# A change to a kernel

A Trainium2 kernel in raw Bass. Each change is traced through the code before it is run; then its result is given, and at the end why.

## The inputs

From the reference program:

~~~python
kernel_name = 'mk_adj_ffn_d1_adj_r2_7d1583'
~~~

The reference program's inputs, by name, type and shape:

~~~text
x: float32 [2048, 256]
adj: int32 [2048, 2048]
nodemask: int32 [2048]
L0_gnn_h_target: float32 [2048, 256]
L0_gnn_ln1_scale: float32 [256]
L0_gnn_ln1_bias: float32 [256]
L0_gnn_Wq: float32 [256, 256]
L0_gnn_bq: float32 [256]
L0_gnn_Wk: float32 [256, 256]
L0_gnn_bk: float32 [256]
L0_gnn_Wv: float32 [256, 256]
L0_gnn_bv: float32 [256]
L0_gnn_Wo: float32 [256, 256]
L0_gnn_bo: float32 [256]
L0_gnn_ln2_scale: float32 [256]
L0_gnn_ln2_bias: float32 [256]
L0_gnn_W1: float32 [256, 1024]
L0_gnn_W2: float32 [1024, 256]
L0_ffn_gate_w: float32 [8, 256]
L0_ffn_w1: float32 [8, 256, 1024]
L0_ffn_b1: float32 [8, 1024]
L0_ffn_w2: float32 [8, 1024, 256]
L0_ffn_b2: float32 [8, 256]
~~~

## The kernel

This version passes the check below. Parts that the changes do not touch are left out, as marked.

~~~python
from contextlib import ExitStack
import concourse.bass as bass
import concourse.mybir as mybir
F32 = mybir.dt.float32
F16 = mybir.dt.float16
BF16 = mybir.dt.bfloat16
I32 = mybir.dt.int32
ALU = mybir.AluOpType
ACT = mybir.ActivationFunctionType
AX_X = mybir.AxisListType.X
P = 128
EPS = 1e-5
BIG = 1e30
AHEAD_QK = 3
RING = 4
UNITS = 16
def evacuated_by(k, g):
    return "act" if g in (0, 2) or (g == 1 and k % 2 == 0) else "dve"
def evac_count(engine, it, k, g):
    pair = {"act": 5, "dve": 3}[engine]
    within = sum(evacuated_by(kk, gg) == engine
                 for kk in range(k % 2 + 1) for gg in range(4) if (kk, gg) <= (k % 2, g))
    return it * (pair * UNITS // 2) + (k // 2) * pair + within
def wait(eng, sem, value):
    if not isinstance(value, int) or value > 0:
        eng.wait_ge(sem, value)
def peeled(eng, n):
    def run(body):
        body(0)
        with eng.Fori(1, n) as i:
            body(i)
    return run
def hold(eng, sem, value, passed):
    wait(eng, sem, value)
    eng.sem_inc(passed, 1)
def build(nc, x, adj, nodemask, h_target, ln1_scale, ln1_bias, Wq, bq, Wk, bk, Wv, bv, Wo, bo,
          ln2_scale, ln2_bias, W1, W2, gate_w, w1, b1, w2, b2, out):
    N, D = x.shape
    H, HD = 8, D // 8
    NT = N // P
    ND = D // P
    F = W1.shape[1]
    NF = F // P
    E, NFE = w1.shape[0], w1.shape[2] // P
    CAP = -(-5 * N // (4 * E))
    SLOTS = E * CAP
    ROWS = [P, P, CAP - 2 * P]
    NG = 4
    GT = NT // NG
    GW = GT * P
    ROUNDS = NT * H // UNITS
    HG = 4
    SCALE = 1.0 / float(HD) ** 0.5
    FAR = float(1 << 20)
    assert GW == 512 and NT == 16 and 4 * HD == P and UNITS == 2 * H
    slots_in = nc.dram_tensor("slots_in", (SLOTS, D), F32, kind="Internal").ap()
    slots_out = nc.dram_tensor("slots_out", (SLOTS, D), F32, kind="Internal").ap()
    with ExitStack() as ctx:
        def sb(name, shape, dt=F32):
            return ctx.enter_context(nc.sbuf_tensor(name, shape, dt))
        def sem(name):
            return ctx.enter_context(nc.semaphore(name))
        ps = ctx.enter_context(nc.psum_tensor("ps", [P, 8, 512], F32))
# ... lines 64 to 67 left out
        work = sb("work", [P, 12800])
        wqkvo = sb("wqkvo", [P, 4, ND, D])
        w1_sb = sb("w1_sb", [P, ND, F])
        adj_sb = sb("adj_sb", [P, N], I32)
        mask_sb = [sb(f"mask{i}", [P, N], BF16) for i in range(2)]
# ... lines 73 to 75 left out
        before = sb("before", [P, P])
# ... lines 77 to 89 left out
        tmpa = sb("tmpa", [P, 2 * NT])
        tmpb = sb("tmpb", [P, 2 * NT])
        vare = sb("vare", [P, 2 * NT])
        sdev = sb("sdev", [P, 2 * NT])
        rstd = sb("rstd", [P, 2 * NT])
        least = sb("least", [P, 2, UNITS])
        rowsum = sb("rowsum", [P, UNITS])
        rinv = sb("rinv", [P, 2, H])
        def view(arena, at, words, dt=F32):
            a = arena[:, at:at + words]
            return a if dt == F32 else a.bitcast(dt)
        kst = view(keys_q_arena, 0, 8192, F16).rearrange("p (h n) -> p h n", h=H)
        qst = view(keys_q_arena, 8192, 8192, F16).rearrange("p (h n) -> p h n", h=H)
        hsT = view(work, 0, 1024).rearrange("p (k n) -> p k n", k=ND)
        htT = view(work, 1024, 1024).rearrange("p (k n) -> p k n", k=ND)
        q_f = view(work, 2048, 1024).rearrange("p (k n) -> p k n", k=ND)
        k_f = view(work, 3072, 1024).rearrange("p (k n) -> p k n", k=ND)
        split = [view(work, 4096 + 2048 * i, 2048, F16).rearrange("p (k n) -> p k n", k=ND)
                 for i in range(4)]
        logits = [view(work, 2048 * i, 2048) for i in range(RING)]
# ... lines 110 to 134 left out
        b2_row = [view(keys_q_arena, 11392 + 256 * i, 256) for i in range(2)]
        b1_e = [view(keys_q_arena, 11904 + 8 * i, 8) for i in range(2)]
        got = [xn, ht]
        x_in = [sem(f"x_in{g}") for g in range(NG)]
        ht_in = [sem(f"ht_in{g}") for g in range(NG)]
        w_in, small_in, zero_done = map(sem, ("w_in", "small_in", "zero_done"))
        consts, gp_step, adj_zeroed = map(sem, ("consts", "gp_step", "adj_zeroed"))
        ln_step, sqrt_done = sem("ln_step"), sem("sqrt_done")
        prep_dve, prep_pe = sem("prep_dve"), sem("prep_pe")
        x_scaled, norm_x_step = sem("x_scaled"), sem("norm_x_step")
        hs_ready, ht_ready, norm_t_step = sem("hs_ready"), sem("ht_ready"), sem("norm_t_step")
        htT_psum, hsT_psum, htT_out, hsT_out = map(sem, ("htT_psum", "hsT_psum", "htT_out", "hsT_out"))
        q_psum, k_psum, v_psum, q_out, k_out, v_out = map(
            sem, ("q_psum", "k_psum", "v_psum", "q_out", "k_out", "v_out"))
        split_step, split_done, stacked = sem("split_step"), sem("split_done"), sem("stacked")
        adj_in, mask_ready, mask_used = sem("adj_in"), sem("mask_ready"), sem("mask_used")
        scores, masked = sem("scores"), sem("masked")
        exp_done, turned = sem("exp_done"), sem("turned")
        pool_passed, dve_passed = sem("pool_passed"), sem("dve_passed")
        evac = {"act": sem("evac_act"), "dve": sem("evac_dve")}
        pv_done, part_out, folded = sem("pv_done"), sem("part_out"), sem("folded")
        rinv_done, ctx_ready = sem("rinv_done"), sem("ctx_ready")
        w2_in, x2_in = sem("w2_in"), sem("x2_in")
        cx_copied, cxT_psum, cxT_out, wo_psum, ffn_step, u_ready = map(
            sem, ("cx_copied", "cxT_psum", "cxT_out", "wo_psum", "ffn_step", "u_ready"))
        uT_psum, uT_out, h_psum, h_out, y_psum, xn3_ready = map(
# ... lines 161 to 171 left out
        def moments(v, n, st, base):
            m, a, b, ve, r = mean[:, 0:n], tmpa[:, 0:n], tmpb[:, 0:n], vare[:, 0:n], rstd[:, 0:n]
            v.tensor_tensor(m, st[:, :, 1], st[:, :, 4], ALU.add).then_inc(ln_step, 1)
            v.tensor_tensor(a, st[:, :, 1], st[:, :, 4], ALU.subtract).then_inc(ln_step, 1)
            v.tensor_tensor(b, st[:, :, 2], st[:, :, 5], ALU.add).then_inc(ln_step, 1)
            v.wait_ge(ln_step, base + 3)
            v.tensor_scalar(m, m, 0.5, None, ALU.mult).then_inc(ln_step, 1)
            v.scalar_tensor_tensor(out=ve, in0=a, scalar=0.25, in1=a, op0=ALU.mult, op1=ALU.mult).then_inc(ln_step, 1)
            v.wait_ge(ln_step, base + 5)
            v.scalar_tensor_tensor(out=a, in0=b, scalar=1.0 / D, in1=ve, op0=ALU.mult, op1=ALU.add).then_inc(ln_step, 1)
            v.wait_ge(ln_step, base + 6)
            v.tensor_scalar(ve, a, EPS, None, ALU.add).then_inc(ln_step, 1)
        def inverse_root(v, n, base, root_sem, root_count):
            a, ve, r = tmpa[:, 0:n], vare[:, 0:n], rstd[:, 0:n]
            v.wait_ge(root_sem, root_count)
            v.reciprocal(r, sdev[:, 0:n]).then_inc(ln_step, 1)
            v.wait_ge(ln_step, base + 8)
            v.tensor_tensor(a, r, r, ALU.mult).then_inc(ln_step, 1)
            v.wait_ge(ln_step, base + 9)
            v.tensor_tensor(a, a, ve, ALU.mult).then_inc(ln_step, 1)
            v.wait_ge(ln_step, base + 10)
            v.tensor_scalar(a, a, -0.5, 1.5, ALU.mult, ALU.add).then_inc(ln_step, 1)
            v.wait_ge(ln_step, base + 11)
            v.tensor_tensor(r, r, a, ALU.mult).then_inc(ln_step, 1)
            v.wait_ge(ln_step, base + 12)
        LN_STEPS = 12
        LN_BEFORE = 32 + LN_STEPS + 16 + LN_STEPS
        LN_CHUNK = 2 * (GT + LN_STEPS)
        DVE_CHUNK = 4 + 4 + 3 + 2 + 4
        def rounds(eng, body):
            body(0, True, False)
            with eng.Fori(1, ROUNDS - 1) as it:
                body(it, False, False)
            body(ROUNDS - 1, False, True)
        block = ctx.enter_context(nc.Block())
        @block.sync
        def _(sp):
            for dst, src, s in ((ht, h_target, ht_in), (xn, x, x_in)):
                for g in range(NG):
                    sp.dma_start(dst[:, g * GT:(g + 1) * GT, :],
                                 src[g * GW:(g + 1) * GW, :].rearrange("(j p) d -> p j d", p=P)).then_inc(s[g], 16)
            sp.dma_start(nm_i[:, :], nodemask.rearrange("(t p) -> t p", p=P)).then_inc(small_in, 16)
            sp.dma_start(gw_rows[:, :], gate_w[:, :]).then_inc(small_in, 16)
            sp.dma_start(b1_rows[:, :], b1.rearrange("e (f p) -> (e f) p", p=P)).then_inc(small_in, 16)
            for i, r in enumerate((bq, bk)):
                sp.dma_start(cols[:, i, :], r.rearrange("(c p) -> p c", p=P), allow_slow_non_contiguous=True).then_inc(small_in, 16)
            for i, r in enumerate((ln1_scale, ln1_bias, bv, bo, ln2_scale, ln2_bias)):
                sp.dma_start(rows_sb[:, i, :], r.partition_broadcast(P)).then_inc(small_in, 16)
            for i, w in enumerate((Wq, Wk, Wv, Wo)):
                sp.dma_start(wqkvo[:, i, :, :], w.rearrange("(k p) n -> p k n", p=P)).then_inc(w_in, 16)
            sp.wait_ge(adj_zeroed, 1)
            zeros = slots_in.rearrange("(p r) d -> p (r d)", p=P)
            for at in range(0, SLOTS * D // P, N // 2):
                sp.dma_start(zeros[:, at:at + N // 2], adj_sb[:, 0:N // 2].bitcast(F32)).then_inc(zero_done, 16)
            with sp.Fori(0, NG) as g:
                sp.wait_ge(split_done, 2 * g + 2)
                for dst, parts in ((qst, (0, 0, 1, 1)), (kst, (2, 3, 2, 3))):
                    for hq in range(4):
                        for slot, part in enumerate(parts):
                            sp.dma_start(
                                dst[HD * slot:HD * (slot + 1), hq:H:4, bass.ds(g * GW, GW)],
                                split[part][HD * hq:HD * (hq + 1), :, bass.ds(g * GW, GW)]).then_inc(stacked, 16)
            sp.wait_ge(htT_psum, NG)
            sp.wait_ge(hsT_psum, NG)
            sp.dma_start(w1_sb[:, :, :], W1.rearrange("(k p) n -> p k n", p=P)).then_inc(w2_in, 16)
            sp.wait_ge(zero_done, 16 * (SLOTS * D // P // (N // 2)))
            sp.dma_start(adj_sb[:, :], adj[0:P, :]).then_inc(adj_in, 16)
            with sp.Fori(1, NT) as t:
                sp.wait_ge(mask_ready, t)
                sp.dma_start(adj_sb[:, :], adj[bass.ds(t * P, P), :]).then_inc(adj_in, 16)
            sp.wait_ge(ctx_ready, NT)
            sp.dma_start(x2[:, :, :], x.rearrange("(t p) d -> p t d", p=P)).then_inc(x2_in, 16)
            sp.dma_start(w2_sb[:, :, :], W2.rearrange("(k p) n -> p k n", p=P)).then_inc(w2_in, 16)
            sp.wait_ge(routed, 1)
            def load_expert(e, i):
                sp.dma_start(ew1[i], w1[bass.ds(e, 1), :, :].rearrange("e (k p) f -> p (e k) f", p=P)).then_inc(ew_in[i], 16)
                sp.dma_start(ew2[i], w2[bass.ds(e, 1), :, :].rearrange("e (k p) f -> p (e k) f", p=P)).then_inc(ew_in[i], 16)
                sp.dma_start(b2_row[i], b2[bass.ds(e, 1), :].rearrange("e d -> (e d)").partition_broadcast(P)).then_inc(b2_in[i], 16)
                sp.dma_start(xin[i][:, 0:2, :],
                             slots_in[bass.ds(e * CAP, 2 * P), :].rearrange("(j p) d -> p j d", p=P)).then_inc(xin_in[i], 16)
                sp.dma_start(xin[i][0:ROWS[2], 2, :],
                             slots_in[bass.ds(e * CAP + 2 * P, ROWS[2]), :]).then_inc(xin_in[i], 16)
            sp.wait_ge(scattered, 16 * 2 * NT)
            load_expert(0, 0)
            load_expert(1, 1)
            with sp.Fori(1, E // 2) as pair:
                for i in range(2):
                    sp.wait_ge(eo_psum, 2 * pair + i - 1)
                    sp.wait_ge(eo_out, 2 * pair + i - 1)
                    load_expert(pair * 2 + i, i)
            with sp.Fori(0, NG) as g:
                sp.wait_ge(mixed, GT * g + GT)
                sp.dma_start(out[bass.ds(g * GW, GW), :].rearrange("(j p) d -> p j d", p=P),
                             x2[:, bass.ds(g * GT, GT), :]).then_inc(stored, 16)
            sp.wait_ge(stored, 16 * NG)
        @block.gpsimd
        def _(pool):
            pool.memset(adj_sb[:, 0:N // 2], 0).then_inc(adj_zeroed, 1)
            pool.memset(ident[:, :], 0.0).then_inc(gp_step, 1)
            pool.memset(fold[:, :], 0.0).then_inc(gp_step, 1)
            pool.memset(before[:, :], 1.0).then_inc(gp_step, 1)
            pool.memset(lower[:, :, :], 1.0).then_inc(gp_step, 1)
            pool.memset(ones[:, :], 1.0).then_inc(consts, 1)
            pool.iota(first_slot[:, :], [[CAP, E]], base=0, channel_multiplier=0,
                      allow_small_or_imprecise_dtypes=True).then_inc(consts, 1)
            pool.wait_ge(gp_step, 4)
            pool.affine_select(out=ident[:, :], in_=ident[:, :], compare_op=ALU.not_equal, fill=1.0,
                               base=0, pattern=[[-1, P]], channel_multiplier=1).then_inc(consts, 1)
            pool.affine_select(out=before[:, :], in_=before[:, :], compare_op=ALU.is_gt, fill=0.0,
                               base=0, pattern=[[1, P]], channel_multiplier=-1).then_inc(consts, 1)
            pool.affine_select(out=lower[:, :, :], in_=lower[:, :, :], compare_op=ALU.is_gt, fill=0.0,
                               base=0, pattern=[[1, E], [-1, E]], channel_multiplier=0).then_inc(consts, 1)
            for j in range(P // HD):
                pool.affine_select(out=fold[:, :], in_=fold[:, :], compare_op=ALU.not_equal, fill=1.0,
                                   base=-HD * j, pattern=[[-1, HD]], channel_multiplier=1).then_inc(gp_step, 1)
                pool.wait_ge(gp_step, 5 + j)
            pool.wait_ge(small_in, 16 * 11)
            pool.wait_ge(prep_dve, 3)
            @peeled(pool, NG)
            def _(g):
                hold(pool, x_scaled, GT * g + GT, pool_passed)
                src = xn[:, bass.ds(g * GT, GT), :]
                pool.tensor_tensor(src, src, rows_sb[:, 0, :].unsqueeze(1).broadcast_to((P, GT, D)), ALU.mult)\
                    .then_inc(norm_x_step, 1)
                hold(pool, norm_x_step, 2 * g + 1, pool_passed)
                pool.tensor_tensor(src, src, rows_sb[:, 1, :].unsqueeze(1).broadcast_to((P, GT, D)), ALU.add)\
                    .then_inc(norm_x_step, 1)
                pool.wait_ge(norm_x_step, 2 * g + 2)
                hold(pool, hsT_psum, g, pool_passed)
                pool.tensor_tensor(hs_c[:, :, :], src,
                                   nmask[:, bass.ds(g * GT, GT)].unsqueeze(2).broadcast_to((P, GT, D)), ALU.mult)\
                    .then_inc(hs_ready, 1)
            for m in range(2):
                pool.wait_ge(adj_in, 16 * (m + 1))
                pool.tensor_scalar(mask_sb[m][:, :], adj_sb[:, :], 0.0, BIG, ALU.is_equal, ALU.mult).then_inc(mask_ready, 1)
            with pool.Fori(1, NT // 2) as pair:
                for m in range(2):
                    pool.wait_ge(adj_in, 32 * pair + 16 * m + 16)
                    hold(pool, mask_used, 2 * pair + m - 1, pool_passed)
                    pool.tensor_scalar(mask_sb[m][:, :], adj_sb[:, :], 0.0, BIG, ALU.is_equal, ALU.mult)\
                        .then_inc(mask_ready, 1)
            @peeled(pool, NG)
            def _(c):
                pool.wait_ge(ctx_ready, NT)
                hold(pool, cxT_psum, c, pool_passed)
                pool.tensor_copy(cx_c, xn[:, bass.ds(c * GT, GT), :]).then_inc(cx_copied, 1)
# ... lines 318 to 331 left out
        def _(act):
# ... lines 333 to 337 left out
            with act.Fori(0, NG) as g:
# ... lines 339 to 343 left out
                for c in range(ND):
                    act.activation(q_f[:, c, :], ps[:, 4 + c, :], ACT.Identity, bias=cols[:, 2, c:c + 1],
                                   scale=-SCALE).then_inc(q_out, 1)
                act.wait_ge(k_psum, g + 1)
                for c in range(ND):
                    act.activation(k_f[:, c, :], ps[:, 6 + c, :], ACT.Identity, bias=cols[:, 1, c:c + 1])\
                        .then_inc(k_out, 1)
            def exponentials(it, k):
                n, s = it * UNITS + k, k % UNITS
                wait(act, masked, 2 * n + 2)
                if s % H == 0:
                    wait(act, ctx_ready, it * 2 + k // H - 1)
                act.activation(logits[s % RING], logits[s % RING], ACT.Exp, bias=least[:, 1, s:s + 1], scale=-1.0,
                               accum_out=rowsum[:, s:s + 1]).then_inc(exp_done, 1)
            def copy_out(it, k, g):
                n = it * UNITS + k
                if g == 0:
                    wait(act, pv_done, n - 1)
                wait(act, turned, 4 * n + g + 1)
                act.activation(probsT[k % 2][:, g * 512:(g + 1) * 512], ps[:, 4 + g % 2, :], ACT.Copy)\
                   .then_inc(evac["act"], 1)
            def partial_contexts(it, k):
                G = it * (UNITS // HG) + (k - 5) // HG
                wait(act, pv_done, G * HG + HG)
                wait(act, folded, G)
                act.activation(ctx_part, ps[:, 6, :], ACT.Copy).then_inc(part_out, 1)
            def act_round(it, first, last):
                for k in range(UNITS):
                    if k % HG == 1 and not (first and k < 5):
                        partial_contexts(it, k)
                    if not (last and k + 1 >= UNITS):
                        exponentials(it, k + 1)
                    for g in range(4):
                        if evacuated_by(k, g) == "act":
                            copy_out(it, k, g)
            exponentials(0, 0)
            rounds(act, act_round)
            partial_contexts(ROUNDS, 1)
            with act.Fori(0, NG) as c:
                act.wait_ge(cxT_psum, c + 1)
                act.activation(ctxT[:, :, :], ps[:, 0:2, :], ACT.Copy).then_inc(cxT_out, 1)
                act.wait_ge(ln_step, LN_BEFORE + c * LN_CHUNK + GT + 7)
# ... lines 386 to 395 left out
            act.wait_ge(route_step, 1)
            act.activation(small[1], small[0], ACT.Exp).then_inc(gate_exp, 1)
            with act.Fori(0, E // 2) as pair:
                for i in range(2):
                    act.wait_ge(xinT_psum, pair * 2 + i + 1)
                    act.activation(xinT[:, :, :], ps[:, 0:2, 0:CAP], ACT.Copy).then_inc(xinT_out, 1)
                    act.wait_ge(b1_ready, pair * 2 + i + 1)
                    for f in range(NFE):
                        act.wait_ge(eh_psum, (pair * 2 + i) * NFE + f + 1)
                        act.activation(ehid[i][:, f, :], ps[:, 2 + f % 4, 0:CAP], ACT.Gelu,
                                       bias=b1_e[i][:, f:f + 1]).then_inc(eh_out, 1)
                    act.wait_ge(eo_out, pair * 2 + i + 1)
                    act.dma_start(slots_out[bass.ds((pair * 2 + i) * CAP, 2 * P), :].rearrange("(j p) d -> p j d", p=P),
                                  eout[i][:, 0:2, :]).then_inc(eo_stored[i], 16)
# ... lines 410 to 412 left out
        def _(v):
            for first, rows_in, arrived in ((0, ht, ht_in), (NT, xn, x_in)):
                for t in range(NT):
                    if t % GT == 0:
                        v.wait_ge(arrived[t // GT], 16)
                    v.bn_stats(stats[:, first + t, :], rows_in[:, t, :]).then_inc(ln_step, 1)
            v.wait_ge(ln_step, 32)
            moments(v, 2 * NT, stats, 32)
            v.wait_ge(small_in, 16 * 11)
            v.tensor_scalar(nm_f[:, :], nm_i[:, :], 1.0, None, ALU.is_equal).then_inc(prep_dve, 1)
            v.tensor_scalar(cols[:, 2, :], cols[:, 0, :], -SCALE, None, ALU.mult).then_inc(prep_dve, 1)
            v.wait_ge(prep_pe, 1)
# ... lines 425 to 455 left out
            def _(g):
                t = ht[:, bass.ds(g * GT, GT), :]
                v.tensor_tensor(t, t, rows_sb[:, 0, :].unsqueeze(1).broadcast_to((P, GT, D)), ALU.mult).then_inc(norm_t_step, 1)
                v.wait_ge(norm_t_step, T0 + 3 * g + 1)
                v.tensor_tensor(t, t, rows_sb[:, 1, :].unsqueeze(1).broadcast_to((P, GT, D)), ALU.add).then_inc(norm_t_step, 1)
                v.wait_ge(norm_t_step, T0 + 3 * g + 2)
                v.tensor_tensor(t, t, nmask[:, bass.ds(g * GT, GT)].unsqueeze(2).broadcast_to((P, GT, D)), ALU.mult)\
                    .then_inc(norm_t_step, 1)
                v.wait_ge(norm_t_step, T0 + 3 * g + 3)
                hold(v, htT_psum, g, dve_passed)
                v.tensor_copy(ht_c[:, :, :], t).then_inc(ht_ready, 1)
                for src, hi, lo, done in ((q_f, split[0], split[1], q_out), (k_f, split[2], split[3], k_out)):
                    hold(v, done, ND * g + ND, dve_passed)
                    hi_g, lo_g = hi[:, :, bass.ds(g * GW, GW)], lo[:, :, bass.ds(g * GW, GW)]
                    v.tensor_copy(hi_g, src[:, :, :]).then_inc(split_step, 1)
                    v.wait_ge(split_step, 2 * g + (1 if done is q_out else 2))
                    v.tensor_tensor(lo_g, src[:, :, :], hi_g, ALU.subtract).then_inc(split_done, 1)
                for j in range(2):
                    v.wait_ge(v_psum, 2 * g + j + 1)
                    v.tensor_tensor(vals[:, bass.ds(g * GT + 2 * j, 2), :],
                                    ps[:, j, :].rearrange("p (j d) -> p j d", j=2),
                                    rows_sb[:, 2, :].unsqueeze(1).broadcast_to((P, 2, D)), ALU.add).then_inc(v_out, 1)
            def mask_and_reduce(it, k, half):
                n, s = it * UNITS + k, k % UNITS
                if half == 0:
                    wait(v, turned, 4 * (n - RING) + 4)
                    if s % H == 0:
                        wait(v, mask_ready, it * 2 + k // H + 1)
                else:
                    wait(v, masked, 2 * n + 1)
                hold(v, scores, 2 * n + half + 1, dve_passed)
                view3 = (lambda a: a[:, half * 1024:(half + 1) * 1024].rearrange("p (b n) -> p b n", b=2))
                v.tensor_tensor_reduce(
                    out=view3(logits[s % RING]), in0=ps[:, 2 * half:2 * half + 2, :],
                    in1=view3(mask_sb[s // H]), scale=1.0, scalar=3.0e38 if half == 0 else least[:, 0, s:s + 1],
                    op0=ALU.add, op1=ALU.min, accum_out=least[:, half, s:s + 1]).then_inc(masked, 1)
            def copy_out(it, k, g):
                n = it * UNITS + k
                wait(v, pv_done, n - 1)
                wait(v, turned, 4 * n + g + 1)
                v.tensor_copy(probsT[k % 2][:, g * 512:(g + 1) * 512], ps[:, 4 + g % 2, :]).then_inc(evac["dve"], 1)
            def normalise(it, k):
                t, par = it * 2 + (k - 11) // H, ((k - 11) // H) % 2
                wait(v, folded, 2 * t + 2)
                wait(v, exp_done, 8 * t + 8)
                v.reciprocal(rinv[:, par, :], rowsum[:, par * H:par * H + H]).then_inc(rinv_done, 1)
                wait(v, rinv_done, t + 1)
                dst = xn[:, bass.ds(t, 1), :] if not isinstance(t, int) else xn[:, t:t + 1, :]
                v.tensor_tensor(dst.rearrange("p a (h d) -> p (a h) d", h=H),
                                ps[:, 7, 0:D].rearrange("p (h d) -> p h d", h=H),
                                rinv[:, par, :].unsqueeze(2).broadcast_to((P, H, HD)), ALU.mult).then_inc(ctx_ready, 1)
            def dve_round(it, first, last):
                for k in range(UNITS):
                    ahead = not (last and k + 2 >= UNITS)
                    if ahead:
                        mask_and_reduce(it, k + 2, 0)
                    if evacuated_by(k, 1) == "dve":
                        copy_out(it, k, 1)
                    if ahead:
                        mask_and_reduce(it, k + 2, 1)
                    if (k + 2) % H == H - 1 and ahead:
                        wait(v, masked, 2 * (it * UNITS + k + 2) + 2)
                        v.sem_inc(mask_used, 1)
                    copy_out(it, k, 3)
                    if k % H == 3 and not (first and k < 11):
                        normalise(it, k)
            for k in range(2):
                for half in range(2):
                    mask_and_reduce(0, k, half)
            rounds(v, dve_round)
            normalise(ROUNDS, 3)
            v.wait_ge(x2_in, 16)
            with v.Fori(0, NG) as c:
                step = c * DVE_CHUNK
                tile = bass.ds(c * GT, GT)
# ... lines 531 to 533 left out
                v.wait_ge(wo_psum, c + 1)
                v.tensor_tensor(u_c, attn, row(3), ALU.add).then_inc(ffn_step, 1)
                v.wait_ge(ffn_step, step + 1)
                v.tensor_tensor(u_c, u_c, nm, ALU.mult).then_inc(ffn_step, 1)
                v.wait_ge(ffn_step, step + 2)
                v.tensor_tensor(u_c, u_c, ht[:, tile, :], ALU.add).then_inc(ffn_step, 1)
                v.wait_ge(ffn_step, step + 3)
                base = LN_BEFORE + c * LN_CHUNK
# ... lines 542 to 551 left out
                v.wait_ge(ffn_step, step + 8)
                v.tensor_tensor(u_c, u_c, row(5), ALU.add).then_inc(ffn_step, 1)
                v.wait_ge(ffn_step, step + 9)
                v.tensor_tensor(u_c, u_c, nm, ALU.mult).then_inc(u_ready, 1)
                v.wait_ge(u_ready, c + 1)
                v.tensor_tensor(x2[:, tile, :], x2[:, tile, :], u_c, ALU.add).then_inc(ffn_step, 1)
                v.wait_ge(ffn_step, step + 10)
                v.wait_ge(y_psum, c + 1)
                v.tensor_tensor(x2[:, tile, :], attn, x2[:, tile, :], ALU.add).then_inc(ffn_step, 1)
                hold(v, ffn_step, step + 11, dve_passed)
                base = base + GT + LN_STEPS
# ... lines 563 to 578 left out
            def link(ins, inc=route_step):
                count[0] += 1
                ins.then_inc(inc, 1)
                v.wait_ge(inc, count[0])
            v.wait_ge(gate_out, NG)
            z, ex, rank, w, sel, pos, keep, slot, pick, prod = small[0:10]
            top, total, inv, chosen, kept = tiny[0:5]
# ... lines 586 to 628 left out
            @peeled(v, E // 2)
            def _(pair):
                for i in range(2):
                    e = pair * 2 + i
                    v.tensor_copy(b1_e[i], b1T[:, bass.ds(e * NFE, NFE)]).then_inc(b1_ready, 1)
                    v.wait_ge(b2_in[i], pair * 16 + 16)
                    wait(v, eo_stored[i], pair * 32)
                    v.wait_ge(eo_psum, e + 1)
                    v.tensor_tensor(eout[i][:, 0:2, :], ps[:, 6, :].rearrange("p (j d) -> p j d", j=2),
                                    b2_row[i].unsqueeze(1).broadcast_to((P, 2, D)), ALU.add).then_inc(mix_step, 1)
                    v.tensor_tensor(eout[i][0:ROWS[2], 2, :], ps[0:ROWS[2], 7, 0:D], b2_row[i][0:ROWS[2], :], ALU.add)\
                        .then_inc(eo_out, 1)
            for t in range(NT):
                if t % GT == 0:
                    v.wait_ge(gathered[t // GT], 32 * GT)
                v.scalar_tensor_tensor(out=x2[:, t, :], in0=got[0][:, t, :], scalar=weight[0][:, t:t + 1],
                                       in1=x2[:, t, :], op0=ALU.mult, op1=ALU.add).then_inc(mix_step, 1)
                v.wait_ge(mix_step, 1 + E + t + 1)
                v.scalar_tensor_tensor(out=x2[:, t, :], in0=got[1][:, t, :], scalar=weight[1][:, t:t + 1],
                                       in1=x2[:, t, :], op0=ALU.mult, op1=ALU.add).then_inc(mixed, 1)
        @block.tensor
        def _(pe):
            pe.wait_ge(consts, 5)
            pe.wait_ge(gp_step, 8)
            pe.wait_ge(prep_dve, 1)
            pe.transpose(ps[:, 0, 0:NT], nm_f[:, :], ident[0:NT, 0:NT]).then_inc(prep_pe, 1)
# ... lines 655 to 658 left out
            def turn_group(src, banks, done):
                for k in range(ND):
                    for j in range(GT):
                        last = pe.transpose(ps[:, banks + k, j * P:(j + 1) * P], src[:, j, k * P:(k + 1) * P], ident[:, :])
                last.then_inc(done, 1)
# ... lines 664 to 666 left out
            def _(g):
                pe.wait_ge(ht_ready, g + 1)
                wait(pe, v_out, 2 * g)
                turn_group(ht_c, 0, htT_psum)
                pe.wait_ge(hs_ready, g + 1)
                turn_group(hs_c, 2, hsT_psum)
                for w, src, bank, ready, done, out_sem in ((0, htT, 4, htT_out, q_psum, q_out),
                                                           (1, hsT, 6, hsT_out, k_psum, k_out)):
                    pe.wait_ge(ready, g + 1)
                    wait(pe, out_sem, ND * g)
                    for c in range(ND):
                        for k in range(ND):
                            last = pe.matmul(ps[:, bank + c, :], wqkvo[:, w, k, c * P:(c + 1) * P], src[:, k, :],
                                             start=(k == 0), stop=(k == ND - 1))
                    last.then_inc(done, 1)
                for j in range(GT):
                    for k in range(ND):
                        last = pe.matmul(ps[:, j // 2, (j % 2) * D:(j % 2 + 1) * D], hsT[:, k, j * P:(j + 1) * P],
                                         wqkvo[:, 2, k, :], start=(k == 0), stop=(k == ND - 1))
                    if j % 2:
                        last.then_inc(v_psum, 1)
            def score(it, k, half):
                n, s = it * UNITS + k, k % UNITS
                wait(pe, masked, 2 * (n - 1) + half + 1)
                at = (it * 2 + k // H) * P
                q = qst[:, s % H, bass.ds(at, P)] if not isinstance(at, int) else qst[:, s % H, at:at + P]
                for c in range(2):
                    last = pe.matmul(ps[:, 2 * half + c, :], q, kst[:, s % H, (2 * half + c) * 512:(2 * half + c + 1) * 512],
                                     start=True, stop=True)
                last.then_inc(scores, 1)
            def turn(it, k, g):
                n = it * UNITS + k
                if g == 0:
                    wait(pe, exp_done, n + 1)
                pk, pg = (k, g - 2) if g >= 2 else (k - 1, g + 2)
                if not (isinstance(n, int) and n == 0 and g < 2):
                    by = evacuated_by(pk, pg)
                    wait(pe, evac[by], evac_count(by, it, pk, pg))
                for b in range(4):
                    s = 4 * g + b
                    last = pe.transpose(ps[:, 4 + g % 2, b * P:(b + 1) * P], logits[k % RING][:, s * P:(s + 1) * P], ident[:, :])
                last.then_inc(turned, 1)
            def contexts(it, k, half):
                n, h = it * UNITS + k, k % H
                if half == 0:
                    for by in ("act", "dve"):
                        wait(pe, evac[by], evac_count(by, it, k, 3))
                    if k % HG == 0:
                        wait(pe, part_out, it * (UNITS // HG) + k // HG)
                for s in range(8 * half, 8 * half + 8):
                    j = s % 4
                    last = pe.matmul(ps[j * HD:(j + 1) * HD, 6, (h % HG) * P:(h % HG + 1) * P],
                                     vals[:, s, h * HD:(h + 1) * HD], probsT[k % 2][:, s * P:(s + 1) * P],
                                     start=(s < 4), stop=(s >= 12))
                if half:
                    last.then_inc(pv_done, 1)
            def fold_parts(it, k):
                G, g2 = it * (UNITS // HG) + (k - 6) // HG, ((k - 6) // HG) % 2
                wait(pe, part_out, G + 1)
                if g2 == 0:
                    wait(pe, ctx_ready, it * 2 + (k - 6) // H)
                for h in range(HG):
                    at = (g2 * HG + h) * HD
                    last = pe.matmul(ps[:, 7, at:at + HD], ctx_part[:, h * P:(h + 1) * P], fold[:, :],
                                     start=True, stop=True)
                last.then_inc(folded, 1)
            def pe_round(it, first, last):
                for k in range(UNITS):
                    turn(it, k, 0)
                    turn(it, k, 1)
                    if not (last and k + AHEAD_QK >= UNITS):
                        score(it, k + AHEAD_QK, 0)
                    if not (first and k == 0):
                        contexts(it, k - 1, 0)
                    turn(it, k, 2)
                    turn(it, k, 3)
                    if not (last and k + AHEAD_QK >= UNITS):
                        score(it, k + AHEAD_QK, 1)
                    if not (first and k == 0):
                        contexts(it, k - 1, 1)
                    if k % HG == 2 and not (first and k < 6):
                        fold_parts(it, k)
            pe.wait_ge(stacked, 16 * NG * 32)
            pe.wait_ge(v_out, 2 * NG)
            for k in range(AHEAD_QK):
                for half in range(2):
                    score(0, k, half)
            rounds(pe, pe_round)
            contexts(ROUNDS, -1, 0)
            contexts(ROUNDS, -1, 1)
            fold_parts(ROUNDS, 2)
            pe.wait_ge(w2_in, 32)
            @peeled(pe, NG)
            def _(c):
                pe.wait_ge(cx_copied, c + 1)
                turn_group(cx_c, 0, cxT_psum)
                pe.wait_ge(cxT_out, c + 1)
                wait(pe, gate_out, c)
                for j in range(GT):
                    for k in range(ND):
                        last = pe.matmul(ps[:, 2 + j // 2, (j % 2) * D:(j % 2 + 1) * D], ctxT[:, k, j * P:(j + 1) * P],
                                         wqkvo[:, 3, k, :], start=(k == 0), stop=(k == ND - 1))
                last.then_inc(wo_psum, 1)
                pe.wait_ge(u_ready, c + 1)
                turn_group(u_c, 0, uT_psum)
                pe.wait_ge(uT_out, c + 1)
                for f in range(NF):
                    wait(pe, h_out, c * NF + f - 3)
                    for k in range(ND):
                        last = pe.matmul(ps[:, 4 + f % 4, :], w1_sb[:, k, f * P:(f + 1) * P], uT[:, k, :],
                                         start=(k == 0), stop=(k == ND - 1))
                    last.then_inc(h_psum, 1)
                pe.wait_ge(h_out, c * NF + NF)
                for j in range(GT):
                    for f in range(NF):
                        last = pe.matmul(ps[:, 2 + j // 2, (j % 2) * D:(j % 2 + 1) * D], hid[:, f, j * P:(j + 1) * P],
                                         w2_sb[:, f, :], start=(f == 0), stop=(f == NF - 1))
                last.then_inc(y_psum, 1)
                pe.wait_ge(xn3_ready, c * GT + GT)
                turn_group(xn3_c, 0, n3T_psum)
                pe.wait_ge(n3T_out, c + 1)
                for j in range(GT):
                    for k in range(ND):
                        last = pe.matmul(ps[:, 2, j * E:(j + 1) * E], xn3T[:, k, j * P:(j + 1) * P], gwT[:, k, :],
                                         start=(k == 0), stop=(k == ND - 1))
                last.then_inc(gate_psum, 1)
# ... lines 793 to 799 left out
            @peeled(pe, E // 2)
            def _(pair):
                for i in range(2):
                    e = pair * 2 + i
                    pe.wait_ge(xin_in[i], pair * 32 + 32)
                    for k in range(ND):
                        for j, r in enumerate(ROWS):
                            last = pe.transpose(ps[:, k, j * P:j * P + r], xin[i][0:r, j, k * P:(k + 1) * P], ident[0:r, 0:r])
                    last.then_inc(xinT_psum, 1)
                    pe.wait_ge(ew_in[i], pair * 32 + 32)
                    pe.wait_ge(xinT_out, e + 1)
                    for f in range(NFE):
                        wait(pe, eh_out, e * NFE + f - 3)
                        for k in range(ND):
                            last = pe.matmul(ps[:, 2 + f % 4, 0:CAP], ew1[i][:, k, f * P:(f + 1) * P], xinT[:, k, :],
                                             start=(k == 0), stop=(k == ND - 1))
                        last.then_inc(eh_psum, 1)
                    pe.wait_ge(eh_out, e * NFE + NFE)
                    wait(pe, eo_out, e)
                    for j, r in enumerate(ROWS):
                        dst = ps[:, 6, j * D:(j + 1) * D] if j < 2 else ps[0:r, 7, 0:D]
                        for f in range(NFE):
                            last = pe.matmul(dst, ehid[i][:, f, j * P:j * P + r], ew2[i][:, f, :],
                                             start=(f == 0), stop=(f == NFE - 1))
                    last.then_inc(eo_psum, 1)
_INS = ["x", "adj", "nodemask", "L0_gnn_h_target", "L0_gnn_ln1_scale", "L0_gnn_ln1_bias", "L0_gnn_Wq", "L0_gnn_bq",
# ... lines 826 to 828 left out
def kernel(**inputs):
# ... lines 830 to 834 left out
    for name in _INS:
        a = np.ascontiguousarray(inputs[name])
        arrays[f"in_{name}"] = a
        args.append(nc.dram_tensor(f"in_{name}", a.shape, mybir.dt.from_np(a.dtype), kind="ExternalInput").ap())
    out = nc.dram_tensor("out", inputs["x"].shape, F32, kind="ExternalOutput").ap()
# ... lines 840 to 843 left out
~~~

## The check

Each version is built for the chip and then run in the instruction-level simulator with its race detector on. The run must end, and the outputs must be finite and agree with the reference within bounds. A version can fail by a data race, a semaphore race, a deadlock, NaN or inf, wrong values, a read of memory that it has not written, or a refusal by the build. The simulator fills memory that was never written with NaN and refuses most reads of bytes that still belong to an earlier tile.

## Change 1, to the kernel above

~~~diff
--- before.py
+++ after.py
@@ -15,12 +15,12 @@
 RING = 4
 UNITS = 16
 def evacuated_by(k, g):
-    return "act" if g in (0, 2) or (g == 1 and k % 2 == 0) else "dve"
+    return "act" if g in (0, 2) or (g == 1 and k % 4 == 0) else "dve"
 def evac_count(engine, it, k, g):
-    pair = {"act": 5, "dve": 3}[engine]
+    four = {"act": 9, "dve": 7}[engine]
     within = sum(evacuated_by(kk, gg) == engine
-                 for kk in range(k % 2 + 1) for gg in range(4) if (kk, gg) <= (k % 2, g))
-    return it * (pair * UNITS // 2) + (k // 2) * pair + within
+                 for kk in range(k % 4 + 1) for gg in range(4) if (kk, gg) <= (k % 4, g))
+    return it * (four * UNITS // 4) + (k // 4) * four + within
 def wait(eng, sem, value):
     if not isinstance(value, int) or value > 0:
         eng.wait_ge(sem, value)
@@ -93,7 +93,8 @@
         sdev = sb("sdev", [P, 2 * NT])
         rstd = sb("rstd", [P, 2 * NT])
         least = sb("least", [P, 2, UNITS])
-        rowsum = sb("rowsum", [P, UNITS])
+        rowsum = sb("rowsum", [P, 2, UNITS])
+        rows2 = sb("rows2", [P, 2, H])
         rinv = sb("rinv", [P, 2, H])
         def view(arena, at, words, dt=F32):
             a = arena[:, at:at + words]
@@ -138,7 +139,7 @@
         x_in = [sem(f"x_in{g}") for g in range(NG)]
         ht_in = [sem(f"ht_in{g}") for g in range(NG)]
         w_in, small_in, zero_done = map(sem, ("w_in", "small_in", "zero_done"))
-        consts, gp_step, adj_zeroed = map(sem, ("consts", "gp_step", "adj_zeroed"))
+        consts, gp_step, zeros_set = map(sem, ("consts", "gp_step", "zeros_set"))
         ln_step, sqrt_done = sem("ln_step"), sem("sqrt_done")
         prep_dve, prep_pe = sem("prep_dve"), sem("prep_pe")
         x_scaled, norm_x_step = sem("x_scaled"), sem("norm_x_step")
@@ -146,7 +147,8 @@
         htT_psum, hsT_psum, htT_out, hsT_out = map(sem, ("htT_psum", "hsT_psum", "htT_out", "hsT_out"))
         q_psum, k_psum, v_psum, q_out, k_out, v_out = map(
             sem, ("q_psum", "k_psum", "v_psum", "q_out", "k_out", "v_out"))
-        split_step, split_done, stacked = sem("split_step"), sem("split_done"), sem("stacked")
+        split_step, split_done = sem("split_step"), sem("split_done")
+        stacked = [sem(f"stacked{hq}") for hq in range(4)]
         adj_in, mask_ready, mask_used = sem("adj_in"), sem("mask_ready"), sem("mask_used")
         scores, masked = sem("scores"), sem("masked")
         exp_done, turned = sem("exp_done"), sem("turned")
@@ -219,24 +221,25 @@
                 sp.dma_start(rows_sb[:, i, :], r.partition_broadcast(P)).then_inc(small_in, 16)
             for i, w in enumerate((Wq, Wk, Wv, Wo)):
                 sp.dma_start(wqkvo[:, i, :, :], w.rearrange("(k p) n -> p k n", p=P)).then_inc(w_in, 16)
-            sp.wait_ge(adj_zeroed, 1)
+            sp.dma_start(adj_sb[:, :], adj[0:P, :]).then_inc(adj_in, 16)
+            sp.wait_ge(zeros_set, 1)
             zeros = slots_in.rearrange("(p r) d -> p (r d)", p=P)
             for at in range(0, SLOTS * D // P, N // 2):
-                sp.dma_start(zeros[:, at:at + N // 2], adj_sb[:, 0:N // 2].bitcast(F32)).then_inc(zero_done, 16)
+                sp.dma_start(zeros[:, at:at + N // 2], mask_sb[1][:, :].bitcast(F32)).then_inc(zero_done, 16)
+            sp.wait_ge(mask_ready, 1)
+            sp.dma_start(adj_sb[:, :], adj[P:2 * P, :]).then_inc(adj_in, 16)
             with sp.Fori(0, NG) as g:
                 sp.wait_ge(split_done, 2 * g + 2)
-                for dst, parts in ((qst, (0, 0, 1, 1)), (kst, (2, 3, 2, 3))):
-                    for hq in range(4):
+                for hq in range(4):
+                    for dst, parts in ((qst, (0, 0, 1, 1)), (kst, (2, 3, 2, 3))):
                         for slot, part in enumerate(parts):
                             sp.dma_start(
                                 dst[HD * slot:HD * (slot + 1), hq:H:4, bass.ds(g * GW, GW)],
-                                split[part][HD * hq:HD * (hq + 1), :, bass.ds(g * GW, GW)]).then_inc(stacked, 16)
+                                split[part][HD * hq:HD * (hq + 1), :, bass.ds(g * GW, GW)]).then_inc(stacked[hq], 16)
             sp.wait_ge(htT_psum, NG)
             sp.wait_ge(hsT_psum, NG)
             sp.dma_start(w1_sb[:, :, :], W1.rearrange("(k p) n -> p k n", p=P)).then_inc(w2_in, 16)
-            sp.wait_ge(zero_done, 16 * (SLOTS * D // P // (N // 2)))
-            sp.dma_start(adj_sb[:, :], adj[0:P, :]).then_inc(adj_in, 16)
-            with sp.Fori(1, NT) as t:
+            with sp.Fori(2, NT) as t:
                 sp.wait_ge(mask_ready, t)
                 sp.dma_start(adj_sb[:, :], adj[bass.ds(t * P, P), :]).then_inc(adj_in, 16)
             sp.wait_ge(ctx_ready, NT)
@@ -266,7 +269,7 @@
             sp.wait_ge(stored, 16 * NG)
         @block.gpsimd
         def _(pool):
-            pool.memset(adj_sb[:, 0:N // 2], 0).then_inc(adj_zeroed, 1)
+            pool.memset(mask_sb[1][:, :], 0.0).then_inc(zeros_set, 1)
             pool.memset(ident[:, :], 0.0).then_inc(gp_step, 1)
             pool.memset(fold[:, :], 0.0).then_inc(gp_step, 1)
             pool.memset(before[:, :], 1.0).then_inc(gp_step, 1)
@@ -285,6 +288,11 @@
                 pool.affine_select(out=fold[:, :], in_=fold[:, :], compare_op=ALU.not_equal, fill=1.0,
                                    base=-HD * j, pattern=[[-1, HD]], channel_multiplier=1).then_inc(gp_step, 1)
                 pool.wait_ge(gp_step, 5 + j)
+            for m in range(2):
+                if m:
+                    pool.wait_ge(zero_done, 16 * (SLOTS * D // P // (N // 2)))
+                pool.wait_ge(adj_in, 16 * (m + 1))
+                pool.tensor_scalar(mask_sb[m][:, :], adj_sb[:, :], 0.0, BIG, ALU.is_equal, ALU.mult).then_inc(mask_ready, 1)
             pool.wait_ge(small_in, 16 * 11)
             pool.wait_ge(prep_dve, 3)
             @peeled(pool, NG)
@@ -301,9 +309,6 @@
                 pool.tensor_tensor(hs_c[:, :, :], src,
                                    nmask[:, bass.ds(g * GT, GT)].unsqueeze(2).broadcast_to((P, GT, D)), ALU.mult)\
                     .then_inc(hs_ready, 1)
-            for m in range(2):
-                pool.wait_ge(adj_in, 16 * (m + 1))
-                pool.tensor_scalar(mask_sb[m][:, :], adj_sb[:, :], 0.0, BIG, ALU.is_equal, ALU.mult).then_inc(mask_ready, 1)
             with pool.Fori(1, NT // 2) as pair:
                 for m in range(2):
                     pool.wait_ge(adj_in, 32 * pair + 16 * m + 16)
@@ -348,13 +353,15 @@
                 for c in range(ND):
                     act.activation(k_f[:, c, :], ps[:, 6 + c, :], ACT.Identity, bias=cols[:, 1, c:c + 1])\
                         .then_inc(k_out, 1)
-            def exponentials(it, k):
+            def exponentials(it, k, half):
                 n, s = it * UNITS + k, k % UNITS
-                wait(act, masked, 2 * n + 2)
-                if s % H == 0:
-                    wait(act, ctx_ready, it * 2 + k // H - 1)
-                act.activation(logits[s % RING], logits[s % RING], ACT.Exp, bias=least[:, 1, s:s + 1], scale=-1.0,
-                               accum_out=rowsum[:, s:s + 1]).then_inc(exp_done, 1)
+                if half == 0:
+                    wait(act, masked, 2 * n + 2)
+                    if s % H == 0:
+                        wait(act, ctx_ready, it * 2 + k // H - 1)
+                part = logits[s % RING][:, half * 1024:(half + 1) * 1024]
+                act.activation(part, part, ACT.Exp, bias=least[:, 1, s:s + 1], scale=-1.0,
+                               accum_out=rowsum[:, half, s:s + 1]).then_inc(exp_done, 1)
             def copy_out(it, k, g):
                 n = it * UNITS + k
                 if g == 0:
@@ -371,12 +378,14 @@
                 for k in range(UNITS):
                     if k % HG == 1 and not (first and k < 5):
                         partial_contexts(it, k)
-                    if not (last and k + 1 >= UNITS):
-                        exponentials(it, k + 1)
                     for g in range(4):
                         if evacuated_by(k, g) == "act":
                             copy_out(it, k, g)
-            exponentials(0, 0)
+                        if g % 2 == 1 and not (last and k + 2 >= UNITS):
+                            exponentials(it, k + 2, g // 2)
+            for k in range(2):
+                for half in range(2):
+                    exponentials(0, k, half)
             rounds(act, act_round)
             partial_contexts(ROUNDS, 1)
             with act.Fori(0, NG) as c:
@@ -497,29 +506,30 @@
             def normalise(it, k):
                 t, par = it * 2 + (k - 11) // H, ((k - 11) // H) % 2
                 wait(v, folded, 2 * t + 2)
-                wait(v, exp_done, 8 * t + 8)
-                v.reciprocal(rinv[:, par, :], rowsum[:, par * H:par * H + H]).then_inc(rinv_done, 1)
-                wait(v, rinv_done, t + 1)
+                wait(v, exp_done, 2 * (8 * t + 8))
+                v.tensor_tensor(rows2[:, par, :], rowsum[:, 0, par * H:par * H + H],
+                                rowsum[:, 1, par * H:par * H + H], ALU.add).then_inc(rinv_done, 1)
+                wait(v, rinv_done, 2 * t + 1)
+                v.reciprocal(rinv[:, par, :], rows2[:, par, :]).then_inc(rinv_done, 1)
+                wait(v, rinv_done, 2 * t + 2)
                 dst = xn[:, bass.ds(t, 1), :] if not isinstance(t, int) else xn[:, t:t + 1, :]
                 v.tensor_tensor(dst.rearrange("p a (h d) -> p (a h) d", h=H),
                                 ps[:, 7, 0:D].rearrange("p (h d) -> p h d", h=H),
                                 rinv[:, par, :].unsqueeze(2).broadcast_to((P, H, HD)), ALU.mult).then_inc(ctx_ready, 1)
             def dve_round(it, first, last):
                 for k in range(UNITS):
-                    ahead = not (last and k + 2 >= UNITS)
-                    if ahead:
-                        mask_and_reduce(it, k + 2, 0)
-                    if evacuated_by(k, 1) == "dve":
-                        copy_out(it, k, 1)
-                    if ahead:
-                        mask_and_reduce(it, k + 2, 1)
-                    if (k + 2) % H == H - 1 and ahead:
-                        wait(v, masked, 2 * (it * UNITS + k + 2) + 2)
+                    ahead = not (last and k + AHEAD_QK >= UNITS)
+                    for half in range(2):
+                        if evacuated_by(k, 2 * half + 1) == "dve":
+                            copy_out(it, k, 2 * half + 1)
+                        if ahead:
+                            mask_and_reduce(it, k + AHEAD_QK, half)
+                    if (k + AHEAD_QK) % H == H - 1 and ahead:
+                        wait(v, masked, 2 * (it * UNITS + k + AHEAD_QK) + 2)
                         v.sem_inc(mask_used, 1)
-                    copy_out(it, k, 3)
                     if k % H == 3 and not (first and k < 11):
                         normalise(it, k)
-            for k in range(2):
+            for k in range(AHEAD_QK):
                 for half in range(2):
                     mask_and_reduce(0, k, half)
             rounds(v, dve_round)
@@ -687,6 +697,8 @@
                         last.then_inc(v_psum, 1)
             def score(it, k, half):
                 n, s = it * UNITS + k, k % UNITS
+                if isinstance(n, int) and n < 4 and half == 0:
+                    pe.wait_ge(stacked[n], 16 * NG * 8)
                 wait(pe, masked, 2 * (n - 1) + half + 1)
                 at = (it * 2 + k // H) * P
                 q = qst[:, s % H, bass.ds(at, P)] if not isinstance(at, int) else qst[:, s % H, at:at + P]
@@ -696,8 +708,8 @@
                 last.then_inc(scores, 1)
             def turn(it, k, g):
                 n = it * UNITS + k
-                if g == 0:
-                    wait(pe, exp_done, n + 1)
+                if g % 2 == 0:
+                    wait(pe, exp_done, 2 * n + 1 + g // 2)
                 pk, pg = (k, g - 2) if g >= 2 else (k - 1, g + 2)
                 if not (isinstance(n, int) and n == 0 and g < 2):
                     by = evacuated_by(pk, pg)
@@ -732,21 +744,15 @@
                 last.then_inc(folded, 1)
             def pe_round(it, first, last):
                 for k in range(UNITS):
-                    turn(it, k, 0)
-                    turn(it, k, 1)
-                    if not (last and k + AHEAD_QK >= UNITS):
-                        score(it, k + AHEAD_QK, 0)
-                    if not (first and k == 0):
-                        contexts(it, k - 1, 0)
-                    turn(it, k, 2)
-                    turn(it, k, 3)
-                    if not (last and k + AHEAD_QK >= UNITS):
-                        score(it, k + AHEAD_QK, 1)
-                    if not (first and k == 0):
-                        contexts(it, k - 1, 1)
+                    for half in range(2):
+                        turn(it, k, 2 * half)
+                        turn(it, k, 2 * half + 1)
+                        if not (first and k == 0):
+                            contexts(it, k - 1, half)
+                        if not (last and k + AHEAD_QK >= UNITS):
+                            score(it, k + AHEAD_QK, half)
                     if k % HG == 2 and not (first and k < 6):
                         fold_parts(it, k)
-            pe.wait_ge(stacked, 16 * NG * 32)
             pe.wait_ge(v_out, 2 * NG)
             for k in range(AHEAD_QK):
                 for half in range(2):
~~~

### Trace

1. The diff, in order.
- `evacuated_by`, `evac_count`: PSUM banks 4/5 copies are split per four units, 9 act and 7 dve.
- `rowsum` becomes `[P, 2, UNITS]`; `rows2` is added.
- `adj_zeroed` becomes `zeros_set`; `stacked` becomes four semaphores.
- sync: adj tile 0 loads early, the zeros come from `mask_sb[1]`, adj tile 1 loads after mask_ready 1, stacking goes hq-outer, and the adj loop starts at 2.
- gpsimd: the memset target changes, and the first two masks move before the normalisation.
- scalar: `exponentials` is halved and runs two units ahead.
- vector: `normalise` adds two sums; masking runs three units ahead.
- tensor: `score` waits `stacked[n]`, `turn` waits per half, contexts go before score, and the whole-stack wait is removed.

2. Evacuation counts. For k%4==0 act takes g 0, 1, 2; for the other three units it takes g 0, 2. That gives 3+6 = 9 for act and 1+2+2+2 = 7 for dve. Per round the counts are 36 and 28. At `contexts(ROUNDS, -1, 0)`, k//4 = -1 and k%4 = 3, so act gives 8·36-9+9 = 288, which is the total. Closed.

3. Are the zeros safe? N=2048 and CAP=320, so SLOTS=2560 and each partition has 5120 words, five DMAs of 1024. `mask_sb[1]` holds 2048 bf16, which is 1024 F32 words. The DMAs follow `sp.wait_ge(zeros_set, 1)`. Mask 1 overwrites only after `pool.wait_ge(zero_done, 16 * (SLOTS * D // P // (N // 2)))`, which is 80, the full count. The removed sync wait on zero_done also ordered the zeros before later writes of `slots_in`; pool now waits itself. The scatter lines are left out.

4. Is the adj chain a cycle? Load 0 gives adj_in 16, pool makes mask 0, mask_ready 1 releases load 1, and adj_in reaches 32. The zero DMAs were issued before sync blocks on mask_ready. Loop trip t=2 waits mask_ready 2; pair=1, m=0 waits adj_in 48. The last trip t=15 gives 256, which pair=7, m=1 wants. One load is in flight at a time, so the shared count is sound. No cycle.

5. Does rowsum get overwritten early? At act k=14 the call is `exponentials(it, 16, 0)`: ctx_ready 2it+1 is required, given by DVE `normalise` at k=11 (t=2it). That needs folded 4it+2 from PE k=10 and part_out 4it+2 from act k=9, both earlier in their streams. At k=6, ctx_ready 2it comes from DVE k=3. In `normalise`, exp_done 16t+16 covers both halves, and rinv_done 2t+1 and 2t+2 order the three operations. Closed.

6. Do the per-half waits cover the transposes? Groups g=0,1 read logits columns 0..1023, after exp_done 2n+1; g=2,3 read 1024..2047, after 2n+2. Closed.

7. Does the new order deadlock? In a middle trip, PE at k turns groups 0 and 1 and runs contexts(k-1,0), which needs evacuations of k-1. Then score(k+3,0) needs masked for k+2, done at DVE k-1. DVE at k copies g=1 if it is its share, then masks k+3 after that score, with the ring wait on turned for unit k-1, already issued on PE. Act's exponentials at k need masked of k+2. All are satisfiable.

8. Is the smaller stacked wait enough for `qst` and `kst`? Each `stacked[hq]` gets 4 groups times 2 destinations times 4 slots, 32 DMAs, 512 in all; `16 * NG * 8` is 512. Head s reads columns with hq = s%4, and units 0..3 wait for hq 0..3. Score reads are covered.

9. The removed `pe.wait_ge(stacked, 16 * NG * 32)` did a second job: it also held the first logits until the stacking DMAs had finished reading their source. Who now protects that source? `split[i]` is `view(work, 4096 + 2048 * i, 2048, F16)`; `logits[i]` is `view(work, 2048 * i, 2048)`. So `logits[2]` is words 4096..6143, exactly `split[0]`, and `logits[3]` is exactly `split[1]`.

10. First trips. The PE prologue is `for k in range(AHEAD_QK)`, units 0, 1, 2, waiting `stacked[0]`, `stacked[1]`, `stacked[2]`. The DVE prologue, now also `range(AHEAD_QK)`, runs `mask_and_reduce(0, 2, 0)`: its turned value 4·(2-4)+4 = -4 is skipped, mask_ready is not waited for at s=2, and `hold(v, scores, 5, dve_passed)` is the cross-engine wait. Scores 5 implies `stacked[0..2]` at 512 and nothing of `stacked[3]`. DVE then writes `logits[2]`, columns 0..1023, on all 128 partitions.

11. The readers: for hq=3, dst qst, parts (0, 0, 1, 1), slots 0 and 1 read `split[0][96:128, :, bass.ds(g * GW, GW)]`, counted only on `stacked[3]`. At g=3 these are issued after all the hq=2 DMAs, so even queue order cannot place them before `stacked[2]` reaches 512; and the Trainium skill's DMA page says completion is not FIFO per issuing engine anyway. The half-0 write covers f16 positions 0..2047 of `split[0]`, which is k=0 with all n, so g=3, k=0 overlaps on partitions 96..127.

12. Could another edge order them? `stacked[3]` is waited on only in `score(0, 3, 0)`, after turn(0, 0..1) in the first round. DVE's earlier program holds on split_done's producers, not on stacking. mask_ready at unit 0 comes from adj loads, independent of stacking. The left-out DVE and PE lines ahead of this write precede the split loops, hence the last stacking DMAs' issue. Nothing closes it.

13. Is unit 3 exposed too? `logits[3]` is written after score 3, which waits `stacked[3]`, so that one is closed. `logits[0]` and `logits[1]` cover hsT, htT, q_f and k_f, whose PE readers are earlier on PE than the scores that DVE waits for, and whose DVE readers are covered by PE's wait for `v_out` ahead of those scores. The finding is unit 2 alone.

14. Weighing. The forecast is a data race: DVE's write of `logits[2]` against the hq=3 stacking DMAs still reading `split[0]`. It is unordered on every schedule, and possible wrong values in head 3 or 7 queries would come later than the detector's report. No deadlock or build refusal was found to come first.

Verdict before the run: it fails with a data race (chance of passing: 5 in 100).

### Result

The version failed with a data race.

~~~text
RaceCondition: Single-core race (core 0)
WRITE(work) without proper synchronization with prior op READ(work) that updates stacked3 to 416, but this WRITE only waited on stacked3 >= 384. The prior op is SDMA packets on HWDGE queue of SP (qSPDynamicHW) engines 0,1,2,3,4,5,6,7,8,9,10,11,12,13,14,15 (#151 on engine 0).
Prior Instruction I-345 :  SP DMACopy out=[dt.float16@keys_q_arena_set:R[SP_tmp_343][[32768, 32], [8192, 2], [1, 512]]] in=[dt.float16@work_set:R[SP_tmp_336][[25600, 32], [2048, 2], [1, 512]]] queue=qSPDynamicHW mode=Copy oob_is_err=True cce_op=AluOpType.bypass single_packet=False ant_dge_precooked=False  update:S[stacked3]+=16
Current Instruction I-2219 : DVE TENSOR_TENSOR_REDUCE_ADD_MIN out=[dt.float32@work_set+4096:[[12800, 128], [1, 1024]], dt.float32@least_set+2:[[32, 128], [1, 1]]] in=[dt.float32@ps_set:[[4096, 128], [1, 1024]], dt.bfloat16@mask0_set:[[2048, 128], [1, 1024]], 300000000000000000000000000000000000000, 1] isa_opcode=174 verify=True op_name=TENSOR_TENSOR_REDUCE_ADD_MIN rd1_en=True subdim=0 shape=CustomDveShape.TTSS imm2=0.0 row=1 perf_max=0 stateful=False 
~~~

## Trying a fix

Steps 9 to 12 found this: `I-345` is an hq=3 load of `qst` reading `split[0]`, `I-2219` writes `logits[2]`, and `stacked3` was assured only to 384, three groups of 128, against 416 in group 3. PE's full wait must precede scores 5 and `turn(0, 0, 0)`, since `probsT` likely overlays `split[2]` and `split[3]`.

~~~diff
--- before.py
+++ after.py
@@ -698,6 +698,7 @@
             def score(it, k, half):
                 n, s = it * UNITS + k, k % UNITS
-                if isinstance(n, int) and n < 4 and half == 0:
-                    pe.wait_ge(stacked[n], 16 * NG * 8)
+                if isinstance(n, int) and n < 3 and half == 0:
+                    for hq in ((n,) if n < 2 else (2, 3)):
+                        pe.wait_ge(stacked[hq], 16 * NG * 8)
                 wait(pe, masked, 2 * (n - 1) + half + 1)
                 at = (it * 2 + k // H) * P
~~~

Scores 5 now follows all four stacked counts at 512, so the write of `logits[2]` follows every read of `split[0]`. The same wait precedes the first turn, and with it every copy into `probsT`. The logits writes of units 0 and 1 touch only words 0 to 4095 and still start early. Sync waits on nothing from scoring while it stacks, so no cycle arises. The remaining risk is a second fault in left-out lines or the reordered rounds. Chance of passing: 88 in 100.

The patched version passed the check.

The run confirms that holding unit 2's scores for `stacked[2]` and `stacked[3]` closes the reported pair; the patched version was not run on a chip. It cures the fault, with somewhat more order than needed: `score(0, 2, 0)` itself reads nothing that `stacked[3]` counts, so its overlap with the hq=3 stacking is given up. That `probsT` overlays `split[2]` and `split[3]` was a guess at left-out lines and stays unproven.

## Why change 1 failed

Before the change, `pe.wait_ge(stacked, 16 * NG * 32)` stood ahead of every score, and so of every logits write, until all stacking had finished. The deciding rule comes from the Trainium skill's page "DMA: Bandwidth & Descriptors": only the full semaphore increment shows that a DMA is done. Nothing else held the first write over `split[0]`, so a chip could stack overwritten queries (not run).

The trace in hindsight. Steps 9 to 11 decided it. Step 10 is false in "nothing of `stacked[3]`": the message credits part of that count. This likely comes from the third group's hq=3 DMAs being issued before the fourth group's hq=2 DMAs, with strongly ordered increments on the same engines; the last group's reads stay uncovered. Step 13's "The finding is unit 2 alone" rested on left-out lines, since the layout of `probsT` is not printed; the patched version passes with its wait ahead of the first turn too, which does not tell whether a second exposure was there. Step 3's CAP=320 follows from E=8, the first dimension of `L0_ffn_w1`. The other counts recompute: 288, 80, 256, 512. The result settles step 12: no left-out edge orders the pair.

To carry over. When one completion wait is split into finer ones, list every buffer whose reuse the old wait also guarded, and check that each first overwrite by an engine of bytes that a DMA reads is still ordered after the full increment of every DMA that reads those bytes.
